# A change to a kernel

A Trainium2 kernel in raw Bass. Each change is traced through the code before it is run; then its result is given, and at the end why.

## The inputs

From the reference program:

~~~python
kernel_name = 'mk_seq_postln_d2_jaxref_r8_1ed09e'
~~~

The reference program's inputs, by name, type and shape:

~~~text
L0_attn_x: float32 [2, 1024, 512]
L0_attn_Win: float32 [64, 512]
L0_attn_bin: float32 [64]
L0_attn_ln1_w: float32 [4, 64]
L0_attn_ln1_b: float32 [4, 64]
L0_attn_phz_re: float32 [4, 64]
L0_attn_phz_im: float32 [4, 64]
L0_attn_lc_re: float32 [4, 64]
L0_attn_lc_im: float32 [4, 64]
L0_attn_sc_lin: float32 [4, 64]
L0_attn_ln2_w: float32 [4, 64]
L0_attn_ln2_b: float32 [4, 64]
L0_attn_W1: float32 [4, 256, 64]
L0_attn_b1: float32 [4, 256]
L0_attn_W2: float32 [4, 64, 256]
L0_attn_b2: float32 [4, 64]
L0_attn_lnl_w: float32 [64]
L0_attn_lnl_b: float32 [64]
L0_attn_Wout: float32 [512, 64]
L0_attn_bout: float32 [512]
L0_ffn_weight: float32 [512, 512]
L0_ffn_lora_A: float32 [8, 512, 16]
L0_ffn_lora_B: float32 [8, 16, 512]
L0_ffn_gw1: float32 [32, 512]
L0_ffn_gb1: float32 [32]
L0_ffn_ln_gamma: float32 [32]
L0_ffn_ln_beta: float32 [32]
L0_ffn_gw2: float32 [8, 32]
L0_ffn_gb2: float32 [8]
L1_attn_w_q: float32 [512, 512]
L1_attn_w_k: float32 [512, 512]
L1_attn_w_v: float32 [512, 512]
L1_attn_w_o: float32 [512, 512]
L1_ffn_gate_w: float32 [2048, 512]
L1_ffn_gate_scale: float32 [2048, 1]
L1_ffn_up_w: float32 [2048, 512]
L1_ffn_up_scale: float32 [2048, 1]
L1_ffn_down_w: float32 [512, 2048]
L1_ffn_down_scale: float32 [512, 1]
~~~

## The kernel

This version passes the check below. Parts that the changes do not touch are left out, as marked.

~~~python
import numpy as np
from contextlib import ExitStack
import concourse.bass as bass
from concourse import mybir
from concourse.alu_op_type import AluOpType as ALU
ACT = mybir.ActivationFunctionType
AX = mybir.AxisListType
F32 = mybir.dt.float32
F32R = mybir.dt.float32r
BF16 = mybir.dt.bfloat16
P = 128
B, L, D = 2, 1024, 512
TOK = B * L
KC = D // P
NT = TOK // P
HALF = L // 2
NL, DH, DFF = 4, 64, 256
FC = DFF // DH
NE, ER = 8, 16
NG = 4 * NE
CAPACITY = int(3.0 * TOK / NE)
NH, DK = 32, 16
GH = 4
NGRP = B * NH // GH
KT = L // P
HID = 2048
HC = HID // P
EPS = 1e-5
THRESH = 0.7
C_ID, C_CEN, C_ONE, C_BLK, C_REV = 0, P, 2 * P, 3 * P, 3 * P + 2
C_END = C_REV + NE
(Q_L1W, Q_L1B, Q_RE, Q_IM, Q_LR, Q_LI, Q_SCL, Q_L2W, Q_L2B, Q_B2, Q_BIN, Q_LNW, Q_LNB) = range(0, 52, 4)
Q_B1 = 52
Q_GS = Q_B1 + NL * FC
Q_US = Q_GS + HC
Q_END = Q_US + HC
R_BOUT, R_DS = 0, D
R_GB1 = 2 * D
R_GAM, R_BET, R_GB2 = R_GB1 + NG, R_GB1 + 2 * NG, R_GB1 + 3 * NG
R_END = R_GB2 + NE
class Chain:
    def __init__(self, engine, sem):
        self.engine, self.sem, self.base, self.n = engine, sem, 0, 0
    def step(self, instruction):
        instruction.then_inc(self.sem, 1)
        self.n += 1
        self.engine.wait_ge(self.sem, self.base + self.n)
def build(nc, x_tok, x_feat, win, w1, w2, wout, main_w, ag_w, lora_b, gw2, wqkv, wo, tern, consts, pcol, prow, out):
    ctx = ExitStack()
    with ctx:
        sem = lambda name: ctx.enter_context(nc.semaphore(name))
        sems = lambda name, n=2: [sem(f"{name}{i}") for i in range(n)]
        def sb(stack, name, shape, dt=F32):
            return stack.enter_context(nc.sbuf_tensor(name, shape, dt))
        psum = ctx.enter_context(nc.psum_tensor("psum", [P, 8, 512], F32))
# ... lines 56 to 121 left out
        tern_sb = sb(cd, "tern_sb", [P, 24, L], F32R)
        at = ExitStack()
        qst = [sb(at, f"qst{i}", [P, GH, L], BF16) for i in range(3)]
        kst = [sb(at, f"kst{i}", [P, GH, L], BF16) for i in range(3)]
        vg = [sb(at, f"vg{i}", [P, KT, GH * 2 * DK]) for i in range(3)]
        o_sb = sb(at, "o_sb", [P, L])
        wraw = sb(at, "wraw", [P, L])
        mx = [sb(at, f"mx{i}", [P, GH, KT, 2]) for i in range(2)]
        nm = sb(at, "nm", [P, GH * KT])
        nmh = sb(at, "nmh", [GH * KT, P], BF16)
        nml = sb(at, "nml", [GH * KT, P], BF16)
        pst = ExitStack()
        probs = [sb(pst, f"probs{i}", [P, L]) for i in range(2 * GH)]
# ... lines 135 to 137 left out
        pst.close()
        at.close()
        x3s = ExitStack()
        x3h = sb(x3s, "x3h", [P, KC, TOK], F32R)
# ... lines 142 to 145 left out
        od = [sb(op, f"od{k}", [P, KC, P]) for k in range(4)]
        x3t = [sb(op, f"x3t{k}", [P, D]) for k in range(8)]
        den_sb = od[0]
        op.close()
        ff = ExitStack()
        hh = [sb(ff, f"hh{k}", [P, HALF], F32R) for k in range(2)]
        hl = [sb(ff, f"hl{k}", [P, HALF], F32R) for k in range(2)]
        sg = [sb(ff, f"sg{k}", [P, HALF]) for k in range(2)]
        hid = [sb(ff, f"hid{k}", [P, HALF]) for k in range(2)]
        yt = sb(ff, "yt", [P, 4, D])
        xin = sb(ff, "xin", [P, 4, D])
        ff.close()
        x3s.close()
        cd.close()
        ps_c = [psum[:, s, :] for s in range(2)]
        ps_b = [psum[:, 2 + s, :] for s in range(2)]
        ps_f = [[psum[:, 4 + 2 * s + k, :] for k in range(2)] for s in range(2)]
        ld_const, ld_x, ld_win, ld_wout = sem("ld_const"), sems("ld_x"), sem("ld_win"), sem("ld_wout")
        ld_xres = sem("ld_xres")
        zeroed, ld_w = sem("zeroed"), sem("ld_w")
        dve_chain, pool_chain, act_chain = sem("dve_chain"), sem("pool_chain"), sem("act_chain")
        mag2_ready, invm_ready, mag_ready, decay_ready = sem("mag2_ready"), sem("invm_ready"), sem("mag_ready"), sem("decay_ready")
        tables_ready = sem("tables_ready")
        inproj = sems("inproj")
        h_ready, centered, squared, hc_copied = sems("h_ready"), sems("centered"), sems("squared"), sems("hc_copied")
        var_sums, var_ready, rstd_ready = sems("var_sums"), sems("var_ready"), sems("rstd_ready")
        spread, z_ready, y_ready, yn_ready = sems("spread"), sems("z_ready"), sems("y_ready"), sems("yn_ready")
        im_in_ready, zi_ready, im_p_ready = sems("im_in_ready"), sems("zi_ready"), sems("im_p_ready")
        up_done, g_ready, down_done = sems("up_done"), sems("g_ready"), sems("down_done")
        ld_bw = sem("ld_bw")
        xres_biased = sem("xres_biased")
        proj_done, var4_ready, rstd4_ready, tile_ready = sem("proj_done"), sem("var4_ready"), sem("rstd4_ready"), sem("tile_ready")
        tr_done, xt_ready, lg_done, lg_ready = sem("tr_done"), sem("xt_ready"), sem("lg_done"), sem("lg_ready")
        gvar_ready, grstd_ready, gh_ready, ght_done, ght_ready = (sem(n) for n in ("gvar_ready", "grstd_ready", "gh_ready", "ght_done", "ght_ready"))
        gates_done, gap_ready, gexp_ready, oh_ready, cnt_done = (sem(n) for n in ("gates_done", "gap_ready", "gexp_ready", "oh_ready", "cnt_done"))
        tmpw_ready, wtr_done, tmpwt_ready = sem("tmpw_ready"), sem("wtr_done"), sem("tmpwt_ready")
        bproj_done, added = sem("bproj_done"), sem("added")
        st_x2 = sem("st_x2")
        ld_qkv, hi_ready, r1_ready, mid_ready, lo_ready, qk_done = (sem(n) for n in ("ld_qkv", "hi_ready", "r1_ready", "mid_ready", "lo_ready", "qk_done"))
        v_done, v_ready, vpad_ready = (sem(n) for n in ("v_done", "v_ready", "vpad_ready"))
        st_parts, st_v, ld_abs = sems("st_parts"), sems("st_v"), sems("ld_abs")
        abs_done, abs_sum, abs_all, thr_ready = (sem(n) for n in ("abs_done", "abs_sum", "abs_all", "thr_ready"))
        ld_stack, ld_v, ld_nm = sems("ld_stack", 3), sems("ld_v", 3), sems("ld_nm", 3)
        ones_ready, mx_done, mx_read, nm_ready, nmt_done, nmt_read = (sem(n) for n in ("ones_ready", "mx_done", "mx_read", "nm_ready", "nmt_done", "nmt_read"))
        nmh_ready = sem("nmh_ready")
        score_done, exp_done, pv_done, o_ready, st_o = (sem(n) for n in ("score_done", "exp_done", "pv_done", "o_ready", "st_o"))
        st_nm = sem("st_nm")
        ld_tern = sem("ld_tern")
        tern_chain = sem("tern_chain")
        qk_dram = nc.dram_tensor("qk_dram", [2, 3, B * D, L], BF16).ap()
        v_dram = nc.dram_tensor("v_dram", [NGRP, L, GH * 2 * DK], F32).ap()
        nm_dram = nc.dram_tensor("nm_dram", [2, GH * KT, P], BF16).ap()
        o_dram = nc.dram_tensor("o_dram", [B * D, L], F32).ap()
        den_dram = nc.dram_tensor("den_dram", [B * NH, L], F32).ap()
        x2_dram = nc.dram_tensor("x2_dram", [TOK, D], F32).ap()
        rec_dram = nc.dram_tensor("rec_dram", [B * NH, L], F32).ap()
        x3_dram = nc.dram_tensor("x3_dram", [TOK, D], F32).ap()
        ld_den, den_ready, st_rec = (sem(n) for n in ("ld_den", "den_ready", "st_rec"))
        ld_rb, normed, oproj_done = sem("ld_rb"), sem("normed"), sem("oproj_done")
        ld_od, ld_x2t, st_x3 = sems("ld_od"), sems("ld_x2t"), sem("st_x3")
        x_added, x_stats, x_mv, x_var, x_rstd, x3_ready = (sem(n) for n in ("x_added", "x_stats", "x_mv", "x_var", "x_rstd", "x3_ready"))
        x3_tr, x3h_ready, x3l_ready = sem("x3_tr"), sem("x3h_ready"), sem("x3l_ready")
        gate_up_done, silu_ready, hid_ready, hh_ready, hl_ready = (sem(n) for n in ("gate_up_done", "silu_ready", "hid_ready", "hh_ready", "hl_ready"))
        ffn_done, yt_ready, ld_xin, st_out = sem("ffn_done"), sem("yt_ready"), sem("ld_xin"), sem("st_out")
        f_added, out_ready = sem("f_added"), sem("out_ready")
        Q_PART, K_PART = (0, 0, 1, 0, 2, 1), (0, 1, 0, 2, 0, 1)
        SR = 6 * DK
        UNITS = [(b, w, c) for b in range(B) for c in range(KC) for w in range(2)]
        NU = len(UNITS)
        first_maxima = [(0, m) for m in range(64)] + ["turn"] + [(1, m) for m in range(32)]
        def first_maxima_after(kind, n):
            if kind == "v":
                at, count = 3 * (n - 2), 3
            else:
                at, count = 3 * (NT - 2) + 4 * (n - 2), 4
            return first_maxima[at:at + count] if at >= 0 else []
        score_bank = lambda c, e: (c + e) % 3
        max_bank = lambda c, m: (3, 6, 7)[(c + m) % 3]
        turn_bank = lambda c: max_bank(c + 1, 2)
        qk_banks = lambda u: slice(0, 2) if u % 2 == 0 else slice(4, 6)
        v_bank = lambda t: (2, 5)[t % 2]
        def over_groups(engine, body):
            body(0, 0)
            with engine.Fori(0, (NGRP - 4) // 3) as i:
                for c in range(1, 4):
                    body(i, c)
            for g in range(NGRP - 3, NGRP):
                body(0, g)
        def at_least(engine, semaphore, i, per, c):
            wait_for(engine, semaphore, i * per + c)
        def wait_for(engine, semaphore, count):
            if not isinstance(count, int) or count > 0:
                engine.wait_ge(semaphore, count)
        def ahead(engine):
            engine.wait_ge(ld_const, 48)
        block = ctx.enter_context(nc.Block())
        @block.sync
        def _(sp):
            sp.dma_start(pc[:, :], pcol).then_inc(ld_const, 16)
            sp.dma_start(cst[:, :], consts).then_inc(ld_const, 16)
            sp.dma_start(pr[:, :], prow).then_inc(ld_const, 16)
            sp.dma_start(win_sb[:, :, :], win.rearrange("(k p) d -> p k d", p=P)).then_inc(ld_win, 16)
            xf = x_feat.rearrange("(k p) t -> p k t", p=P)
            for s in range(2):
                for b in range(B):
                    t0 = b * L + s * HALF
                    sp.dma_start(xt[:, :, t0:t0 + HALF], xf[:, :, t0:t0 + HALF]).then_inc(ld_x[s], 16)
            def load_layer(i):
                for b in range(B):
                    r = slice(DH * b, DH * b + DH)
                    sp.dma_start(w1bd[r, :, r], w1[i].rearrange("d (c f) -> d c f", c=FC)).then_inc(ld_w, 16)
                    sp.dma_start(w2bd[r, :, r], w2[i].rearrange("(c f) d -> f c d", c=FC)).then_inc(ld_w, 16)
            sp.wait_ge(zeroed, 4)
            load_layer(0)
            for b in range(B):
                sp.dma_start(wout_sb[DH * b:DH * b + DH, b, :], wout).then_inc(ld_wout, 16)
            sp.dma_start(xres[:, :, :], x_tok.rearrange("(t p) d -> p t d", p=P)).then_inc(ld_xres, 16)
            sp.dma_start(main_sb[:, :, :], main_w.rearrange("(k p) n -> p k n", p=P)).then_inc(ld_bw, 16)
            sp.dma_start(ag_sb[:, :, :], ag_w.rearrange("(k p) n -> p k n", p=P)).then_inc(ld_bw, 16)
            sp.dma_start(lorab_sb[:, :], lora_b).then_inc(ld_bw, 16)
            for t in range(4):
                sp.dma_start(gw2_sb[NG * t:NG * t + NG, t, :], gw2).then_inc(ld_bw, 16)
            with sp.Fori(1, NL) as i:
                for s in range(2):
                    sp.wait_ge(down_done[s], i)
                for b in range(B):
                    r = slice(DH * b, DH * b + DH)
                    sp.dma_start(w1bd[r, :, r], w1[bass.ds(i, 1)].rearrange("o d (c f) -> (o d) c f", c=FC)).then_inc(ld_w, 16)
                    sp.dma_start(w2bd[r, :, r], w2[bass.ds(i, 1)].rearrange("o (c f) d -> (o f) c d", c=FC)).then_inc(ld_w, 16)
            for s in range(2):
                sp.wait_ge(yn_ready[s], NL + 1)
            sp.dma_start(wqkv_sb[:, :, :], wqkv.rearrange("w (k p) n -> p (w k) n", p=P)).then_inc(ld_qkv, 16)
            for q in range(4):
                sp.wait_ge(tile_ready, NT + 4 * q + 4)
                sp.dma_start(x2_dram.rearrange("(t p) d -> p t d", p=P)[:, 4 * q:4 * q + 4, :], xres[:, 4 * q:4 * q + 4, :]).then_inc(st_x2, 16)
            def load_stack(i, c):
                rows = lambda w, n: qk_dram[w, n].rearrange("(g j d) t -> g d j t", j=GH, d=DK)[i * 3 + c] if isinstance(i, int) else \
                    qk_dram[w, n].rearrange("(g j d) t -> g d j t", j=GH, d=DK)[bass.ds(i * 3 + c, 1)].rearrange("o d j t -> (o d) j t")
                for st, w, order in ((qst, 0, Q_PART), (kst, 1, K_PART)):
                    for m, n in enumerate(order):
                        sp.dma_start(st[c % 3][DK * m:DK * m + DK, :, :], rows(w, n)).then_inc(ld_stack[c % 3], 16)
            def load_v(i, c):
                src = v_dram[bass.ds(i * 3 + c, 1)].rearrange("o (k p) n -> p (o k) n", p=P)
                sp.dma_start(vg[c % 3][:, :, :], src).then_inc(ld_v[c % 3], 16)
            def load_nm(i, c):
                at_least(sp, nmt_read, i, 3, c + 1)
                for r, src in ((0, nmh), (1, nml)):
                    sp.dma_start(nm_dram[r], src[:, :]).then_inc(st_nm, 16)
                at_least(sp, st_nm, i, 3 * 32, 32 * (c + 1))
                sp.dma_start(qst[c % 3][SR:SR + 2, :, :].rearrange("r j t -> r (j t)"), nm_dram.rearrange("r p t -> r (p t)")).then_inc(ld_nm[c % 3], 16)
            def store_parts(u):
                b, w, c = UNITS[u]
                sp.wait_ge(lo_ready, u + 1)
                r0 = b * D + P * c
                sp.dma_start(qk_dram[w, :, r0:r0 + P, :].rearrange("n p t -> p n t"), parts[u % 2][:, :, :]).then_inc(st_parts[u % 2], 16)
            def store_v(t):
                sp.wait_ge(v_ready, t + 1)
                b, t0 = t // KT, t % KT * P
                dst = v_dram[b * NGRP // B:(b + 1) * NGRP // B, t0:t0 + P, :].rearrange("g p n -> p g n")
                sp.dma_start(dst, vpad[t % 2][:, :, :].rearrange("p (g j) e -> p g (j e)", j=GH)).then_inc(st_v[t % 2], 16)
# ... lines 306 to 324 left out
            def store_o(i, c):
                at_least(sp, o_ready, i, 3, c + 1)
                for j in range(GH):
                    r0 = (i * 3 + c) * (GH * DK) + DK * j
                    sp.dma_start(o_dram[bass.ds(r0, DK), :], o_sb[2 * DK * j:2 * DK * j + DK, :]).then_inc(st_o, 16)
                    sp.dma_start(den_dram[bass.ds((i * 3 + c) * GH + j, 1), :], o_sb[2 * DK * j + DK:2 * DK * j + DK + 1, :]).then_inc(st_o, 16)
            def group(i, c):
                last = isinstance(i, int) and 3 * i + c + 2 >= NGRP
                if not last:
                    at_least(sp, score_done, i, 192, 64 * c)
                    load_stack(i, c + 2)
                if not (isinstance(i, int) and 3 * i + c == 0):
                    store_o(i, c - 1)
                if not last:
                    at_least(sp, pv_done, i, 48, 16 * c)
                    load_v(i, c + 2)
                if not (isinstance(i, int) and 3 * i + c + 1 >= NGRP):
                    load_nm(i, c + 1)
# ... lines 343 to 375 left out
            def store_x3(q):
                for k in range(4):
                    t, slot = 4 * q + k, 4 * (q % 2) + k
                    sp.wait_ge(x3_ready, t + 1)
                    sp.dma_start(x3_dram[P * t:P * t + P, :], x3t[slot][:, :]).then_inc(st_x3, 16)
# ... lines 381 to 388 left out
            def write_out(n):
                wait_for(sp, f_added, n * 4)
                sp.dma_start(xin[:, :, :], x3_dram.rearrange("(n k p) d -> p n k d", p=P, k=4)[:, bass.ds(n, 1)].rearrange("p o k d -> p (o k) d")).then_inc(ld_xin, 16)
                for k in range(4):
                    sp.wait_ge(out_ready, n * 4 + k + 1)
                    sp.dma_start(out[bass.ds(n * HALF + k * P, P), :], yt[:, k, :]).then_inc(st_out, 16)
# ... lines 395 to 399 left out
        def _(pool):
# ... lines 401 to 404 left out
            def ln_rstd(n, s):
                pool.wait_ge(var_ready[s], n + 1)
                nc.gpsimd.tensor_tensor(rstd8[s][:, :], var8[s][:, :], mhalf[:, 0:8], ALU.pow).then_inc(rstd_ready[s], 1)
# ... lines 408 to 427 left out
            def rstd_tiles(r):
                for q in range(4):
                    sl = slice(4 * q, 4 * q + 4)
                    pool.wait_ge(var4_ready, 4 * r + q + 1)
                    nc.gpsimd.tensor_tensor(rstd[:, sl], varr[:, sl], mhalf[:, sl], ALU.pow).then_inc(rstd4_ready, 1)
# ... lines 433 to 450 left out
            for c in range(24):
                w = c // 8
                pool.dma_start(wraw[:, :], tern[c]).then_inc(ld_tern, 16)
                pool.wait_ge(ld_tern, 16 * c + 16)
                pch.step(nc.gpsimd.tensor_scalar(tern_sb[:, c, :], wraw[:, :], thr[:, w:w + 1], None, ALU.is_gt))
                pch.step(nc.gpsimd.tensor_scalar(wraw[:, :], wraw[:, :], nthr[:, w:w + 1], None, ALU.is_lt))
                pch.step(nc.gpsimd.tensor_tensor(tern_sb[:, c, :], tern_sb[:, c, :].bitcast(F32), wraw[:, :], ALU.subtract))
            for r, applied in ((0, x3_ready), (4, out_ready)):
# ... lines 459 to 470 left out
            def ln_square(n, s):
                act.wait_ge(centered[s], n + 1)
                nc.scalar.activation(sq[s][:, :], ps_c[s], ACT.Square).then_inc(squared[s], 1)
                nc.scalar.activation(hc[s][:, :], ps_c[s], ACT.Copy).then_inc(hc_copied[s], 1)
# ... lines 475 to 498 left out
            def evac_x(n, t):
                act.wait_ge(tr_done, n + 1)
                nc.scalar.activation(x1t[:, :, P * t:P * t + P], psum[:, 4 + n % 2, :].rearrange("p (k t) -> p k t", k=KC), ACT.Copy).then_inc(xt_ready, 1)
# ... lines 502 to 520 left out
            def abs_chunk(c):
                act.wait_ge(ld_abs[c % 2], 16 * (c // 2) + 16)
                nc.scalar.activation(wabs[:, c % 2, :], wabs[:, c % 2, :], ACT.Abs, accum_out=absum[:, c:c + 1]).then_inc(abs_done, 1)
            def hi_part(u):
                act.wait_ge(qk_done, u + 1)
                if u >= 2:
                    act.wait_ge(st_parts[u % 2], 16 * (u // 2))
                nc.scalar.activation(parts[u % 2][:, 0, :], psum[:, qk_banks(u), :].rearrange("p a t -> p (a t)"), ACT.Copy).then_inc(hi_ready, 1)
            def mid_part(u):
                act.wait_ge(r1_ready, u + 1)
                nc.scalar.activation(parts[u % 2][:, 1, :], resid[u % 2][:, :], ACT.Copy).then_inc(mid_ready, 1)
# ... lines 532 to 548 left out
            def group(i, c):
                first = isinstance(i, int) and 3 * i + c == 0
                for e in range(2 * GH * KT):
                    n, a = e // 2, e % 2
                    at_least(act, score_done, i, 192, 64 * c + e + 1)
                    if e % (2 * GH) == 0:
                        at_least(act, pv_done, i, 48, 16 * c + 2 * (n // GH) - 2)
                    nc.scalar.activation(probs[n % (2 * GH)][:, a * HALF:a * HALF + HALF], psum[:, score_bank(c, e), :], ACT.Exp, scale=DK ** -0.5).then_inc(exp_done, 1)
                    if e == 2 * GH - 1 and not first:
                        copy_o(i, c - 1)
            def copy_o(i, c):
                at_least(act, pv_done, i, 48, 16 * c + 16)
                at_least(act, st_o, i, 3 * 128, 128 * c)
                nc.scalar.activation(o_sb[:, :], psum[:, 4:6, :].rearrange("p a t -> p (a t)"), ACT.Copy).then_inc(o_ready, 1)
# ... lines 563 to 568 left out
            def ffn_block(n):
                for f in range(HC):
                    act.wait_ge(gate_up_done, n * HC + f + 1)
                    wait_for(act, hid_ready, n * HC + f - 1)
                    nc.scalar.activation(sg[f % 2][:, :], psum[:, 4 + 2 * (f % 2), :], ACT.Silu, scale=pc[:, Q_GS + f:Q_GS + f + 1]).then_inc(silu_ready, 1)
                    act.wait_ge(hid_ready, n * HC + f + 1)
                    wait_for(act, ffn_done, n * HC + f - 1)
                    nc.scalar.activation(hh[f % 2][:, :], hid[f % 2][:, :], ACT.Copy).then_inc(hh_ready, 1)
# ... lines 577 to 580 left out
        def _(dve):
# ... lines 582 to 595 left out
            tt(w(0), w(0), w(1), ALU.add)
            ts(w(8), w(0), 1e-30, None, ALU.is_ge, ALU.bypass)
            nc.vector.tensor_scalar(w(2), w(0), 1e-30, None, ALU.max).then_inc(mag2_ready, 1)
            dve.wait_ge(invm_ready, 1)
            nc.vector.tensor_tensor(w(4), w(2), w(3), ALU.mult).then_inc(mag_ready, 1)
# ... lines 601 to 610 left out
            tt(w(0), w(0), w(1), ALU.add)
            ts(w(12), w(0), -1.0, None, ALU.mult, ALU.bypass)
            n = 1
            while n < L:
# ... lines 615 to 623 left out
                if n < L:
# ... lines 625 to 627 left out
                    tt(w(6), w(0), w(1), ALU.subtract)
                    ts(w(7), w(9), 2.0, None, ALU.mult, ALU.bypass)
                    tt(w(0), w(6), w(6), ALU.mult)
                    tt(w(1), w(7), w(7), ALU.mult)
# ... lines 632 to 638 left out
            def ln_var(n, s):
                dve.wait_ge(var_sums[s], n + 1)
                nc.vector.tensor_scalar(var8[s][:, :], ps_b[s][:, 0:8], EPS, None, ALU.add).then_inc(var_ready[s], 1)
            def ln_scale(n, s):
                dve.wait_ge(spread[s], n + 1)
                dve.wait_ge(hc_copied[s], n + 1)
                nc.vector.tensor_tensor(z[s][:, :], ps_b[s], hc[s][:, :], ALU.mult).then_inc(z_ready[s], 1)
            start, PER = ch.n, 8
            with dve.Fori(0, NL) as i:
# ... lines 648 to 653 left out
                for s in range(2):
                    sl = slice(s * HALF, s * HALF + HALF)
                    dve.wait_ge(y_ready[s], i + 1)
                    tt(re_in[s][:, :], cos[:, bass.ds(i, 1), sl].rearrange("p o t -> p (o t)"), y[s][:, :], ALU.mult)
                    first = wcol(11) if s == 0 else zr[0][:, HALF - 1:HALF]
                    ch.step(nc.vector.tensor_tensor_scan(zr[s][:, :], wcol(13).to_broadcast([P, HALF]), re_in[s][:, :], first, ALU.mult, ALU.add))
                    dve.wait_ge(im_in_ready[s], i + 1)
                    first = wcol(12) if s == 0 else zi[0][:, HALF - 1:HALF]
                    nc.vector.tensor_tensor_scan(zi[s][:, :], wcol(13).to_broadcast([P, HALF]), im_in[s][:, :], first, ALU.mult, ALU.add).then_inc(zi_ready[s], 1)
                    tt(re_p[s][:, :], cos[:, bass.ds(i, 1), sl].rearrange("p o t -> p (o t)"), zr[s][:, :], ALU.mult)
# ... lines 664 to 682 left out
            def ln_tiles(r, q, projected):
# ... lines 684 to 690 left out
                for t in range(4 * q, 4 * q + 4):
                    dve.wait_ge(dve_chain, ch.n - 3 if t % 4 == 0 else ch.n - 3)
                    ch.step(nc.vector.bn_aggr(mv[:, t, :], stats[:, t % 4, :]))
                sl = slice(4 * q, 4 * q + 4)
                nc.vector.tensor_scalar(varr[:, sl], mv[:, sl, 1], EPS, None, ALU.add).then_inc(var4_ready, 1)
                dve.wait_ge(rstd4_ready, 4 * r + q + 1)
                for t in range(4 * q, 4 * q + 4):
# ... lines 698 to 703 left out
            G = lambda k: gs[:, k, :]
# ... lines 705 to 707 left out
            red(G(0), gh[:, :, :], ALU.add)
            ts(G(0), G(0), 1.0 / NG, None, ALU.mult, ALU.bypass)
            tt(gh[:, :, :], gh[:, :, :], over(G(0), NG), ALU.subtract)
            tt(gsq[:, :, :], gh[:, :, :], gh[:, :, :], ALU.mult)
# ... lines 712 to 716 left out
            tt(gh[:, :, :], gh[:, :, :], row(R_BET, NG, NT), ALU.add)
            nc.vector.tensor_scalar(gh[:, :, :], gh[:, :, :], 0.0, None, ALU.max).then_inc(gh_ready, 1)
            E_ = lambda k: ge[:, k, :, :]
            revb = rev.unsqueeze(1).to_broadcast([P, NT, NE])
            dve.wait_ge(gates_done, 1)
            tt(E_(0), psum[:, 5, 0:P].rearrange("p (t e) -> p t e", t=NT), row(R_GB2, NE, NT), ALU.add)
            def top(k, gates, best):
                red(best, gates, ALU.max)
                tt(E_(2), gates, over(best, NE), ALU.is_equal)
                tt(E_(2), E_(2), revb, ALU.mult)
                red(G(6), E_(2), ALU.max)
                tt(oh[:, k, :, :], E_(2), over(G(6), NE), ALU.is_equal)
            top(0, E_(0), G(3))
            ts(E_(3), oh[:, 0, :, :], -3e38, None, ALU.mult, ALU.bypass)
            tt(E_(1), E_(0), E_(3), ALU.add)
            top(1, E_(1), G(7))
            nc.vector.tensor_tensor(G(4), G(7), G(3), ALU.subtract).then_inc(gap_ready, 1)
            nc.vector.tensor_copy(E_(4), oh[:, 0, :, :]).then_inc(oh_ready, 1)
            dve.wait_ge(gexp_ready, 1)
            ts(G(8), G(5), 1.0, None, ALU.add, ALU.bypass)
            ch.step(nc.vector.reciprocal(G(8), G(8)))
            tt(G(9), G(5), G(8), ALU.mult)
            dve.wait_ge(cnt_done, 1)
            red(cnt[:, :, :], psum[:, 4, 0:2 * P].rearrange("p (k t e) -> p k e t", k=2, t=NT), ALU.add)
            ts(cnt[:, :, :], cnt[:, :, :], float(CAPACITY), 1.0 / ER, ALU.is_le, ALU.mult)
            for k in range(2):
                tt(E_(k), oh[:, k, :, :], over(G(8 + k), NE), ALU.mult)
                tt(E_(k), E_(k), cnt[:, k, :].unsqueeze(1).to_broadcast([P, NT, NE]), ALU.mult)
            tt(wexp[:, :, :], E_(0), E_(1), ALU.add)
            for q in range(4):
                sl = slice(4 * q, 4 * q + 4)
                nc.vector.tensor_tensor(tmpw[:, sl, :].rearrange("p t (e r) -> p t e r", e=NE), lg[:, sl, 0:P].rearrange("p t (e r) -> p t e r", e=NE),
                                        wexp[:, sl, :].unsqueeze(3).to_broadcast([P, 4, NE, ER]), ALU.mult).then_inc(tmpw_ready, 1)
            for q in range(4):
                ln_tiles(1, q, bproj_done)
            def first_part(u):
                dve.wait_ge(hi_ready, u + 1)
                if u >= 2:
                    dve.wait_ge(lo_ready, u - 1)
                nc.vector.tensor_tensor(resid[u % 2][:, :], psum[:, qk_banks(u), :].rearrange("p a t -> p (a t)"), parts[u % 2][:, 0, :], ALU.subtract).then_inc(r1_ready, 1)
            def last_part(u):
                dve.wait_ge(mid_ready, u + 1)
                nc.vector.tensor_tensor(parts[u % 2][:, 2, :], resid[u % 2][:, :], parts[u % 2][:, 1, :], ALU.subtract).then_inc(lo_ready, 1)
            def maximum(i, c, m):
                qt, j, a = m // (2 * GH), m // 2 % GH, m % 2
                at_least(dve, mx_done, i, 192, 64 * c + m + 1)
                nc.vector.tensor_reduce(mx[c % 2][:, j, qt, a:a + 1], psum[:, max_bank(c, m), :], AX.X, ALU.max).then_inc(mx_read, 2)
            def finish_maxima(i, c):
                at_least(dve, mx_read, i, 2 * 192, 2 * (64 * c + 64))
                at_least(dve, nmt_done, i, 3, c)
                nc.vector.tensor_reduce(nm[:, :].rearrange("p (j q) -> p j q", j=GH), mx[c % 2][:, :, :, :], AX.X, ALU.max, negate=True).then_inc(nm_ready, 1)
                at_least(dve, nmt_done, i, 3, c + 1)
                if not (isinstance(i, int) and 3 * i + c == 0):
                    dve.wait_ge(ld_nm[(c - 1) % 3], ((i + (c - 1) // 3) + 1) * 16)
                ch2.step(nc.vector.tensor_copy(nmh[:, :], psum[0:GH * KT, turn_bank(c), 0:P]))
                nc.vector.tensor_tensor(nml[:, :], psum[0:GH * KT, turn_bank(c), 0:P], nmh[:, :], ALU.subtract).then_inc(nmt_read, 1)
            def first_maxima_of(kind, n):
                for what in first_maxima_after(kind, n):
                    if what == "turn":
                        finish_maxima(0, 0)
                    else:
                        maximum(0, *what)
            ch2 = Chain(dve, nmh_ready)
            dve.wait_ge(tmpwt_ready, 4)
            dve.wait_ge(bproj_done, NT)
            dve.wait_ge(tr_done, 2 * NT)
            dve.wait_ge(st_x2, 64)
            for k in range(2):
                nc.vector.memset(vpad[k][:, :, DK:DK + 1], 1.0).then_inc(vpad_ready, 1)
                nc.vector.memset(vpad[k][:, :, DK + 1:], 0.0).then_inc(vpad_ready, 1)
            for k in range(3):
                nc.vector.memset(kst[k][SR:SR + 2, :, :], 1.0).then_inc(ones_ready, 1)
            for f, u in ((first_part, 0), (first_part, 1), (last_part, 0), (last_part, 1)):
                f(u)
            for t in range(NT):
                first_maxima_of("v", t)
            for u in range(2, NU):
                first_part(u)
                if u >= 3:
                    last_part(u - 1)
                if u == 12:
                    dve.wait_ge(abs_done, 24)
                    nc.vector.tensor_reduce(absum3[:, :], absum[:, :].rearrange("p (w c) -> p w c", w=3), AX.X, ALU.add).then_inc(abs_sum, 1)
                if u == 13:
                    dve.wait_ge(abs_all, 1)
                    ts(thr[:, :], psum[:, 2, 0:3], 1.0 / (D * HID), THRESH, ALU.mult, ALU.mult)
                    nc.vector.tensor_scalar(nthr[:, :], thr[:, :], -1.0, None, ALU.mult).then_inc(thr_ready, 1)
                first_maxima_of("u", u)
            last_part(NU - 1)
            def group(i, c):
                ch2.base, ch2.n = i * 3 + c + 1, 0
                g = 3 * i + c if isinstance(i, int) else 1
                if g + 1 < NGRP:
                    for m in range(32, 64):
                        maximum(i, c + 1, m)
                    finish_maxima(i, c + 1)
                if g + 2 < NGRP:
                    for m in range(32):
                        maximum(i, c + 2, m)
            over_groups(dve, group)
            dve.wait_ge(ld_den, 16)
            nc.vector.reciprocal(den_sb[:, :, :], den_sb[:, :, :]).then_inc(den_ready, 1)
            def normalise(q):
                dve.wait_ge(ld_rb, 64 * q + 64)
                dve.wait_ge(ld_od[q % 2], 64 * (q // 2) + 64)
                for k in range(4):
                    nc.vector.tensor_tensor(od[k][:, :, :], od[k][:, :, :], rb[:, :, P * k:P * k + P], ALU.mult).then_inc(normed, 1)
            def ln_stats(r, q, x, added):
                for k in range(4):
                    dve.wait_ge(added, q * 4 + k + 1)
                    nc.vector.bn_stats(stats[:, k, :], x(k)).then_inc(x_stats, 1)
                dve.wait_ge(x_stats, q * 4 + 4 * r + 4)
                nc.vector.memset(varr[:, 0:4], EPS).then_inc(x_mv, 1)
                for k in range(4):
                    nc.vector.bn_aggr(mv[:, k, :], stats[:, k, :]).then_inc(x_mv, 1)
                dve.wait_ge(x_mv, q * 5 + 5 * r + 5)
                nc.vector.tensor_tensor(varr[:, 0:4], mv[:, 0:4, 1], varr[:, 0:4], ALU.add).then_inc(x_var, 1)
            def ln_apply(r, q, x, ready):
                dve.wait_ge(x_rstd, q + r + 1)
                for k in range(4):
                    nc.vector.tensor_scalar(x(k), x(k), mv[:, k, 0:1], rstd[:, k:k + 1], ALU.subtract, ALU.mult).then_inc(ready, 1)
            normalise(0)
            for q in range(4):
                x = lambda k: x3t[4 * (q % 2) + k][:, :]
                dve.wait_ge(ld_x2t[q % 2], 64 * (q // 2) + 64)
                for k in range(4):
                    dve.wait_ge(oproj_done, 4 * q + k + 1)
                    nc.vector.tensor_tensor(x(k), psum[:, k, :], x(k), ALU.add).then_inc(x_added, 1)
                ln_stats(0, q, x, x_added)
                if q < 3:
                    normalise(q + 1)
                ln_apply(0, q, x, x3_ready)
                for t in range(4 * q, 4 * q + 4):
                    dve.wait_ge(x3h_ready, t + 1)
                    nc.vector.tensor_tensor(x3l[:, :, P * t:P * t + P], psum[:, 4 + t % 4, :].rearrange("p (k t) -> p k t", k=KC), x3h[:, :, P * t:P * t + P].bitcast(F32), ALU.subtract).then_inc(x3l_ready, 1)
            yk = lambda k: yt[:, k, :]
            def hidden(n, f):
                dve.wait_ge(silu_ready, n * HC + f + 1)
                wait_for(dve, hl_ready, n * HC + f - 1)
                nc.vector.scalar_tensor_tensor(hid[f % 2][:, :], psum[:, 5 + 2 * (f % 2), :], pc[:, Q_US + f:Q_US + f + 1], sg[f % 2][:, :], ALU.mult, ALU.mult).then_inc(hid_ready, 1)
                dve.wait_ge(hh_ready, n * HC + f + 1)
                wait_for(dve, ffn_done, n * HC + f - 1)
                nc.vector.tensor_tensor(hl[f % 2][:, :], hid[f % 2][:, :], hh[f % 2][:, :].bitcast(F32), ALU.subtract).then_inc(hl_ready, 1)
            def finish(n):
                dve.wait_ge(ld_xin, n * 16 + 16)
                for k in range(4):
                    dve.wait_ge(yt_ready, n * 4 + k + 1)
                    nc.vector.tensor_tensor(yk(k), yk(k), xin[:, k, :], ALU.add).then_inc(f_added, 1)
                ln_stats(4, n, yk, f_added)
                ln_apply(4, n, yk, out_ready)
            def block_of_tokens(n, first):
                for f in range(HC):
                    hidden(n, f)
                    if f == 0 and not first:
                        finish(n - 1)
                dve.wait_ge(ffn_done, n * HC + HC)
                wait_for(dve, st_out, n * 64)
                for k in range(4):
                    nc.vector.tensor_tensor(yk(k), psum[:, k, :], pr[:, R_DS:R_DS + D], ALU.mult).then_inc(yt_ready, 1)
            dve.wait_ge(x3_tr, NT)
            dve.wait_ge(x3l_ready, NT)
            dve.wait_ge(st_x3, 16 * NT)
            block_of_tokens(0, True)
# ... lines 880 to 883 left out
        def _(pe):
# ... lines 885 to 894 left out
            def ln_center(n, s):
                pe.wait_ge(h_ready[s], n + 1)
                mm(ps_c[s], center, h[:, s, :], start=True, stop=True).then_inc(centered[s], 1)
            def ln_sums(n, s):
                pe.wait_ge(squared[s], n + 1)
                for t in range(4):
                    last = mm(ps_b[s][:, 2 * t:2 * t + 2], sq[s][:, P * t:P * t + P], blk_mean, start=True, stop=True)
                last.then_inc(var_sums[s], 1)
            def ln_spread(n, s):
                pe.wait_ge(rstd_ready[s], n + 1)
                for t in range(4):
                    for b in range(B):
                        last = mm(ps_b[s][DH * b:DH * b + DH, P * t:P * t + P], rstd8[s][:, 2 * t + b:2 * t + b + 1].to_broadcast([P, DH]), ident, start=True, stop=True)
                last.then_inc(spread[s], 1)
# ... lines 909 to 930 left out
            def out_proj(q):
                for t in range(4 * q, 4 * q + 4):
                    b, s = t // (NT // B), (t // 4) % 2
                    if t < 4:
                        pe.wait_ge(yn_ready[0], NL + 1)
                        pe.wait_ge(yn_ready[1], NL + 1)
                        pe.wait_ge(ld_wout, 32)
                    else:
                        pe.wait_ge(added, t - 3)
                    mm(psum[:, t % 4, :], y[s][:, P * (t % 4):P * (t % 4) + P], wout_sb[:, b, :], start=True, stop=True).then_inc(proj_done, 1)
            def transpose_x(n, t):
                pe.wait_ge(tile_ready, n + 1)
                if n >= 2:
                    pe.wait_ge(xt_ready, n - 1)
                if n == NT:
                    pe.wait_ge(ght_ready, 1)
                for k in range(KC):
                    last = nc.tensor.transpose(psum[:, 4 + n % 2, P * k:P * k + P], xres[:, t, P * k:P * k + P], ident)
                last.then_inc(tr_done, 1)
            def lora_gate(t):
                pe.wait_ge(xt_ready, t + 1)
                if t >= 2:
                    pe.wait_ge(lg_ready, t - 1)
                for k in range(KC):
                    last = mm(psum[:, 6 + t % 2, 0:P + NG], x1t[:, k, P * t:P * t + P], ag_sb[:, k, :], start=(k == 0), stop=(k == KC - 1))
                last.then_inc(lg_done, 1)
            def main_proj(q):
                for t in range(4 * q, 4 * q + 4):
                    pe.wait_ge(added, NT + t - 3)
                    for k in range(KC):
                        mm(psum[:, t % 4, :], x1t[:, k, P * t:P * t + P], main_sb[:, k, :], start=(k == 0), stop=False)
            out_proj(0)
            pe.wait_ge(ld_bw, 16 * 7)
            for q in range(4):
                if q < 3:
                    out_proj(q + 1)
                for t in range(4 * q, 4 * q + 4):
                    transpose_x(t, t)
                    if t >= 1:
                        lora_gate(t - 1)
            lora_gate(NT - 1)
            main_proj(0)
            pe.wait_ge(gh_ready, 1)
            for q in range(4):
                last = nc.tensor.transpose(psum[:, 4, P * q:P * q + P], gh[:, 4 * q:4 * q + 4, :].rearrange("p t n -> p (t n)"), ident)
            last.then_inc(ght_done, 1)
            pe.wait_ge(ght_ready, 1)
            for q in range(4):
                last = mm(psum[:, 5, 4 * NE * q:4 * NE * q + 4 * NE], ght[:, q, :], gw2_sb[:, :, :].rearrange("p t e -> p (t e)"), start=True, stop=True)
            last.then_inc(gates_done, 1)
            pe.wait_ge(oh_ready, 1)
            mm(psum[:, 4, 0:2 * P], ones, oh[:, :, :, :].rearrange("p k t e -> p (k t e)"), start=True, stop=True).then_inc(cnt_done, 1)
            for q in range(4):
                if q >= 1:
                    main_proj(q)
                pe.wait_ge(tmpw_ready, q + 1)
                if q == 0:
                    pe.wait_ge(lg_ready, NT)
                if q >= 2:
                    pe.wait_ge(tmpwt_ready, q - 1)
                for t in range(4):
                    last = nc.tensor.transpose(psum[:, 6 + q % 2, P * t:P * t + P], tmpw[:, 4 * q + t, :], ident)
                last.then_inc(wtr_done, 1)
                pe.wait_ge(tmpwt_ready, q + 1)
                for t in range(4 * q, 4 * q + 4):
                    mm(psum[:, t % 4, :], tmpwt[:, t, :], lorab_sb[:, :], start=False, stop=True).then_inc(bproj_done, 1)
                if q >= 1:
                    for t in range(4 * q - 4, 4 * q):
                        transpose_x(NT + t, t)
            for t in range(NT - 4, NT):
                transpose_x(NT + t, t)
            def maximum(i, c, m):
                qt, j, a = m // (2 * GH), m // 2 % GH, m % 2
                if m == 0:
                    pe.wait_ge(ld_stack[c % 3], ((i + c // 3) + 1) * 192)
                if m == 2:
                    at_least(pe, nmt_read, i, 3, c)
                at_least(pe, mx_read, i, 2 * 192, 2 * (64 * c + m - 2))
                mm(psum[:, max_bank(c, m), :], qst[c % 3][0:SR, j, P * qt:P * qt + P], kst[c % 3][0:SR, j, a * HALF:a * HALF + HALF], start=True, stop=True).then_inc(mx_done, 1)
            def turn_maxima(i, c):
                at_least(pe, nm_ready, i, 3, c + 1)
                nc.tensor.transpose(psum[0:GH * KT, turn_bank(c), 0:P], nm[:, :], ident).then_inc(nmt_done, 1)
            def first_maxima_of(kind, n):
                for what in first_maxima_after(kind, n):
                    if what == "turn":
                        turn_maxima(0, 0)
                    else:
                        maximum(0, *what)
            def project_unit(u):
                b, w, c = UNITS[u]
                if u >= 2:
                    pe.wait_ge(r1_ready, u - 1)
                if u == 3:
                    pe.wait_ge(v_ready, NT)
                for a in range(2):
                    for k in range(KC):
                        last = mm(psum[:, qk_banks(u), :][:, a, :], wqkv_sb[:, w * KC + k, P * c:P * c + P], x1t[:, k, b * L + a * HALF:b * L + a * HALF + HALF], start=(k == 0), stop=(k == KC - 1))
                last.then_inc(qk_done, 1)
            def project_v(t):
                if t == 1:
                    pe.wait_ge(r1_ready, 2)
                if t >= 2:
                    pe.wait_ge(v_ready, t - 1)
                for k in range(KC):
                    last = mm(psum[:, v_bank(t), :], x1t[:, k, P * t:P * t + P], wqkv_sb[:, 2 * KC + k, :], start=(k == 0), stop=(k == KC - 1))
                last.then_inc(v_done, 1)
            pe.wait_ge(ld_qkv, 16)
            pe.wait_ge(xt_ready, 2 * NT)
            pe.wait_ge(added, 2 * NT)
            for u in range(2):
                project_unit(u)
            for t in range(NT):
                project_v(t)
                first_maxima_of("v", t)
            for u in range(2, NU):
                if u == 13:
                    pe.wait_ge(abs_sum, 1)
                    mm(psum[:, 2, 0:3], ones, absum3[:, :], start=True, stop=True).then_inc(abs_all, 1)
                project_unit(u)
                first_maxima_of("u", u)
            pe.wait_ge(ones_ready, 3)
            pe.wait_ge(thr_ready, 1)
            def scores(i, c, e):
                n, a = e // 2, e % 2
                kt, j = n // GH, n % GH
                at_least(pe, exp_done, i, 192, 64 * c + e - 2)
                mm(psum[:, score_bank(c, e), :], kst[c % 3][0:SR + 2, j, P * kt:P * kt + P], qst[c % 3][0:SR + 2, j, a * HALF:a * HALF + HALF], start=True, stop=True).then_inc(score_done, 1)
            def gather(i, c, kt, a):
                at_least(pe, exp_done, i, 192, 64 * c + 2 * GH * kt + 2 * GH)
                if kt == 0 and a == 0:
                    at_least(pe, o_ready, i, 3, c)
                    pe.wait_ge(ld_v[c % 3], ((i + c // 3) + 1) * 16)
                for j in range(GH):
                    r = slice(2 * DK * j, 2 * DK * j + 2 * DK)
                    last = mm(psum[r, 4 + a, :], vg[c % 3][:, kt, r], probs[(GH * kt + j) % (2 * GH)][:, a * HALF:a * HALF + HALF], start=(kt == 0), stop=(kt == KT - 1))
                last.then_inc(pv_done, 1)
            def group(i, c):
                g = 3 * i + c if isinstance(i, int) else 1
                if g == 0:
                    pe.wait_ge(r1_ready, NU)
                pe.wait_ge(ld_nm[c % 3], ((i + c // 3) + 1) * 16)
                for h in range(2 * KT):
                    kt, a = h // 2, h % 2
                    ahead_by = 1 if h < KT else 2
                    for k in range(4):
                        if g + ahead_by < NGRP:
                            maximum(i, c + ahead_by, 4 * ((h + KT) % (2 * KT)) + k)
                        scores(i, c, 4 * h + k)
                        if h == KT and k == 0 and g + 1 < NGRP:
                            turn_maxima(i, c + 1)
                    if kt > 0:
                        gather(i, c, kt - 1, a)
                    elif g > 0:
                        gather(i, c - 1, KT - 1, a)
            over_groups(pe, group)
            for a in range(2):
                gather(0, NGRP - 1, KT - 1, a)
            def out_projection(q):
                if q == 0:
                    pe.wait_ge(ld_qkv, 32)
                    pe.wait_ge(o_ready, NGRP)
                for k in range(4):
                    pe.wait_ge(normed, 4 * q + k + 1)
                    if q > 0:
                        pe.wait_ge(x_added, 4 * q - 4 + k + 1)
                    for c in range(KC):
                        last = mm(psum[:, k, :], od[k][:, c, :], wo_sb[:, c, :], start=(c == 0), stop=(c == KC - 1))
                    last.then_inc(oproj_done, 1)
            out_projection(0)
            for q in range(4):
                if q < 3:
                    out_projection(q + 1)
                for k in range(4):
                    t = 4 * q + k
                    pe.wait_ge(x3_ready, t + 1)
                    if q > 0:
                        pe.wait_ge(x3l_ready, t - 3)
                    for c in range(KC):
                        last = nc.tensor.transpose(psum[:, 4 + k, P * c:P * c + P], x3t[4 * (q % 2) + k][:, P * c:P * c + P], ident)
                    last.then_inc(x3_tr, 1)
            def gate_up(n, f):
                wait_for(pe, hid_ready, n * HC + f - 1)
                cols = slice(P * (f % 8), P * (f % 8) + P)
                for w in range(2):
                    for k in range(KC):
                        for x in (x3h, x3l):
                            last = mm(psum[:, 4 + 2 * (f % 2) + w, :], tern_sb[:, 8 * w + 2 * k + f // 8, cols], x[:, k, bass.ds(n * HALF, HALF)],
                                      start=(k == 0 and x is x3h), stop=(k == KC - 1 and x is x3l))
                last.then_inc(gate_up_done, 1)
            def down(n, f):
                pe.wait_ge(hl_ready, n * HC + f + 1)
                if f == 0:
                    wait_for(pe, yt_ready, n * 4)
                cols = slice(D * (f % 2), D * (f % 2) + D)
                for k in range(4):
                    for x in (hh, hl):
                        last = mm(psum[:, k, :], x[f % 2][:, P * k:P * k + P], tern_sb[:, 16 + f // 2, cols], start=(f == 0 and x is hh), stop=(f == HC - 1 and x is hl))
                last.then_inc(ffn_done, 1)
# ... lines 1129 to 1132 left out
            def ffn_block(n, last):
                for f in range(HC):
                    down(n, f)
                    if f + 2 < HC:
                        gate_up(n, f + 2)
                    elif not last:
                        gate_up(n + 1, f + 2 - HC)
# ... lines 1140 to 1143 left out
def kernel(**inputs):
# ... lines 1145 to 1162 left out
    columns = [both(attn(n)).T for n in ("ln1_w", "ln1_b", "phz_re", "phz_im", "lc_re", "lc_im", "sc_lin", "ln2_w", "ln2_b", "b2")]
    columns += [np.broadcast_to(both(attn(n))[:, None], (P, 4)) for n in ("bin", "lnl_w", "lnl_b")]
    columns += [both(attn("b1").reshape(NL, FC, DH)).reshape(NL * FC, P).T]
    columns += [tf(n).reshape(HC, P).T for n in ("gate_scale", "up_scale")]
# ... lines 1167 to 1187 left out
    args = [nc.dram_tensor(name, value.shape, mybir.dt.from_np(value.dtype), kind="ExternalInput").ap() for name, value in arrays.items()]
    out = nc.dram_tensor("out", [TOK, D], F32, kind="ExternalOutput").ap()
    build(nc, *args, out)
    result = run_bass_kernel_spmd(nc, [arrays], core_ids=[0])
    return result.results[0]["out"].reshape(B, L, D)
~~~

## The check

Each version is built for the chip and then run in the instruction-level simulator with its race detector on. The run must end, and the outputs must be finite and agree with the reference within bounds. A version can fail by a data race, a semaphore race, a deadlock, NaN or inf, wrong values, a read of memory that it has not written, or a refusal by the build. The simulator fills memory that was never written with NaN and refuses most reads of bytes that still belong to an earlier tile.

## Change 1, to the kernel above

~~~diff
--- before.py
+++ after.py
@@ -791,6 +791,7 @@
             for t in range(NT):
                 first_maxima_of("v", t)
             for u in range(2, NU):
+                first_maxima_of("u", u)
                 first_part(u)
                 if u >= 3:
                     last_part(u - 1)
@@ -801,7 +802,6 @@
                     dve.wait_ge(abs_all, 1)
                     ts(thr[:, :], psum[:, 2, 0:3], 1.0 / (D * HID), THRESH, ALU.mult, ALU.mult)
                     nc.vector.tensor_scalar(nthr[:, :], thr[:, :], -1.0, None, ALU.mult).then_inc(thr_ready, 1)
-                first_maxima_of("u", u)
             last_part(NU - 1)
             def group(i, c):
                 ch2.base, ch2.n = i * 3 + c + 1, 0
@@ -1010,8 +1010,8 @@
             def turn_maxima(i, c):
                 at_least(pe, nm_ready, i, 3, c + 1)
                 nc.tensor.transpose(psum[0:GH * KT, turn_bank(c), 0:P], nm[:, :], ident).then_inc(nmt_done, 1)
-            def first_maxima_of(kind, n):
-                for what in first_maxima_after(kind, n):
+            def first_maxima_of(kind, n, start=0, end=None):
+                for what in first_maxima_after(kind, n)[start:end]:
                     if what == "turn":
                         turn_maxima(0, 0)
                     else:
@@ -1023,6 +1023,7 @@
                 if u == 3:
                     pe.wait_ge(v_ready, NT)
                 for a in range(2):
+                    first_maxima_of("u", u, 2 * a, 2 * a + 2)
                     for k in range(KC):
                         last = mm(psum[:, qk_banks(u), :][:, a, :], wqkv_sb[:, w * KC + k, P * c:P * c + P], x1t[:, k, b * L + a * HALF:b * L + a * HALF + HALF], start=(k == 0), stop=(k == KC - 1))
                 last.then_inc(qk_done, 1)
@@ -1047,7 +1048,6 @@
                     pe.wait_ge(abs_sum, 1)
                     mm(psum[:, 2, 0:3], ones, absum3[:, :], start=True, stop=True).then_inc(abs_all, 1)
                 project_unit(u)
-                first_maxima_of("u", u)
             pe.wait_ge(ones_ready, 3)
             pe.wait_ge(thr_ready, 1)
             def scores(i, c, e):
~~~

### Trace

1. The diff, hunk by hunk.
 - DVE, `for u in range(2, NU)`: `first_maxima_of("u", u)` moves from the end of the body to the top, ahead of `first_part(u)`. It touches `mx`, banks 3, 6 and 7, `mx_done` and `mx_read`.
 - DVE: the old call is removed.
 - PE `first_maxima_of`: gains `start=0, end=None`, which slice the list.
 - PE `project_unit`: `first_maxima_of("u", u, 2 * a, 2 * a + 2)` now precedes each half `a`.
 - PE unit loop: the old call after `project_unit(u)` is removed.

2. Slicing. `first_maxima_after(kind, n)` returns a list, possibly empty. The "v" callers use the defaults, so `[0:None]` gives the whole list. For "u", [0:2] and [2:4] together cover the four entries. For u=15, `at` = 42 + 4·13 = 94 and the list has 64 + 1 + 32 = 97 entries, so three remain: two, then one. No entry is lost or doubled within a unit.

3. Middle trip, u=7. `at` = 42 + 20 = 62, which gives (0,62), (0,63), "turn", (1,0). PE issues the two maxima, then half 0, then the turn and (1,0), then half 1. The turn waits on `nm_ready` ≥ 1. DVE now reaches `finish_maxima(0, 0)` before `first_part(7)`, and in the same entry order. DVE waits there for `mx_read` ≥ 128 and `nmt_done` ≥ 1, neither of which needs unit 7's projection. On its own terms this ordering does not cycle: `project_unit(7)` waits for `r1_ready` ≥ 6, which `first_part(5)` gives.

4. Banks for u≥2. `qk_banks` uses 0–1 or 4–5. `max_bank` gives 3, 6 or 7, and `turn_bank(0)` is `max_bank(1, 2)` = (3,6,7)[0] = 3. A maximum placed between the halves therefore never enters the bank of an open projection group, and `start=True` clears only its own bank's bits. The question of a broken accumulation closes here.

5. Callers of `project_unit`. The old call to `first_maxima_of("u", u)` stood only in `for u in range(2, NU)`. The new one lives inside `project_unit`, which is also called by `for u in range(2): project_unit(u)`. Does `first_maxima_after("u", 0)` return an empty list? The "u" branch is `at, count = 3 * (NT - 2) + 4 * (n - 2), 4`. With NT=16 and n=0, `at` = 42 − 8 = 34, and for n=1 it is 38. The guard `if at >= 0` does not empty either. So u=0 returns (0,34) to (0,37), and u=1 returns (0,38) to (0,41).

6. The first instruction this puts on PE. `maximum(0, 0, 34)` skips the `m == 0` and `m == 2` waits and runs `at_least(pe, mx_read, i, 2 * 192, 2 * (64 * c + m - 2))`, which is `mx_read` ≥ 2·32 = 64. It stands before any projection matmul of unit 0. Can `mx_read` reach 64 there? The printed increments are all in DVE `maximum`, `.then_inc(mx_read, 2)`, so 32 reductions must have finished.

7. DVE's position. After the memsets it runs `for f, u in ((first_part, 0), ...)`. `first_part(0)` waits for `hi_ready` ≥ 1. The ACT line that gives it, `hi_part(0)`, waits for `qk_done` ≥ 1. `qk_done` is incremented by `last.then_inc(qk_done, 1)` at the end of `project_unit(0)`, which PE has not reached. DVE's first `maximum` comes later still, in the v loop, and itself waits for `mx_done` ≥ 1, which only a PE maximum increments. At this point `mx_read` is 0.

8. The cycle is PE (`mx_read` ≥ 64) → DVE (`hi_ready` ≥ 1) → ACT (`qk_done` ≥ 1) → PE. PE's waits stand in its own program, so no later PE instruction can free it. No timing changes this.

9. Could another fault be met earlier? The stages before `project_unit(0)` are unchanged. The matmul on `qst[0]` and `kst[0]`, which would run without unit 0's parts ever loaded, sits behind the blocked wait and never executes, so no unwritten read is reached. The doubled maxima 34–41, which DVE would not match, lie beyond it too. Operand shapes are those of the existing maxima, so no new hardware rule is involved.

10. Weighing. The u≥2 reordering holds on the lines printed. The extra calls for u=0 and u=1 create a circular wait on every schedule, and it comes first. The forecast is a hang at PE's wait for `mx_read` ≥ 64.

Verdict before the run: it deadlocks (chance of passing: 2 in 100).

### Result

The version deadlocked.

~~~text
DeadlockException: Deadlock detected!
simulate(): machine quiescent with 48 timeline(s) still parked — deadlock:
  core 0 I-104: parked on SemWait { wait: SyncWait { sync_type: semaphore, id: 182, ant_name: Some("lo_ready"), wait_mode: sem_ge_imm, wait_value: Some(1), wait_reg: None }, receive_overhead_ns: 0 }
  core 0 I-1414: parked on SemWait { wait: SyncWait { sync_type: semaphore, id: 183, ant_name: Some("qk_done"), wait_mode: sem_ge_imm, wait_value: Some(1), wait_reg: None }, receive_overhead_ns: 8 }
  core 0 I-4113: parked on SemWait { wait: SyncWait { sync_type: semaphore, id: 179, ant_name: Some("hi_ready"), wait_mode: sem_ge_imm, wait_value: Some(1), wait_reg: None }, receive_overhead_ns: 7 }
[cut]
~~~

## Trying a fix

Steps 5 to 8 found this fault. The message has waits for `hi_ready` ≥ 1, `qk_done` ≥ 1 and `lo_ready` ≥ 1 parked, as step 7's chain requires; PE's `mx_read` line is not among those shown before the cut. Units 0 and 1 must issue no maxima, while later units keep the split.

~~~diff
--- before.py
+++ after.py
@@ -1024,5 +1024,6 @@
                     pe.wait_ge(v_ready, NT)
                 for a in range(2):
-                    first_maxima_of("u", u, 2 * a, 2 * a + 2)
+                    if u >= 2:
+                        first_maxima_of("u", u, 2 * a, 2 * a + 2)
                     for k in range(KC):
                         last = mm(psum[:, qk_banks(u), :][:, a, :], wqkv_sb[:, w * KC + k, P * c:P * c + P], x1t[:, k, b * L + a * HALF:b * L + a * HALF + HALF], start=(k == 0), stop=(k == KC - 1))
~~~

Units 0 and 1 again project first, and from unit 2 PE and DVE issue the same entries in the same order. Banks 3, 6 and 7 stay apart from the projection banks. The remaining risk is unit 7: entry (1, 0) waits for `ld_stack[1]` before half 1, while DVE has only finished `last_part(5)`. A left-out sync line that loads this stack after a later store would deadlock; it is likely issued earlier. Chance of passing: 88 in 100.

The patched version passed the check.

The run confirms that keeping maxima out of units 0 and 1 cures the hang; the patched version was not run on a chip. It gives up no part of the change from unit 2 on. The cause's "as step 7's chain requires" is false for `lo_ready`: `store_parts(0)` waits for it, outside that chain. The forecast guessed at left-out sync lines. The guard `at >= 0` is another place to mend.

## Why change 1 failed

The rule comes from the code: a wait whose only increments lie behind it in a cycle never ends. A chip would hang too (not run); the Trainium skill's hang guide names unsatisfiable semaphore waits as a usual cause. Before the change, the "u" calls came only from `for u in range(2, NU)`, which hid the weak guard `at >= 0`.

The trace in hindsight. The forecast before the first run was right. Step 5 decided it, by finding the callers for u=0 and u=1 and computing 34 and 38; steps 6 to 8 follow the cycle correctly.

Step 3 is false where it says "neither of which needs unit 7's projection". The `turn_maxima` that gives `nmt_done` ≥ 1 is the third entry of its list, so PE issues it only after half 0 of `project_unit(7)`. No cycle follows, since that half needs `r1_ready` ≥ 6, given by `first_part(5)`, and the two maxima ahead of it need at most `mx_read` ≥ 122, given by DVE's maxima through (0, 60), ahead of `first_part(6)`.

The patched version passed with the interleaving inside `project_unit` and the earlier DVE call both in place for units 2 and up; no run tested either alone. The doubled maxima 34 to 41 of step 9 are absent there, because `project_unit` makes the call only for `u >= 2`.

To carry over. When a call moves into a helper, list every caller of that helper and evaluate the call's guard at the new arguments. Here a guard on an offset, `at >= 0`, let units 0 and 1 through although the "u" call had only ever been made from unit 2 on.
